# A change to a kernel

A Trainium2 kernel in Tile. Each change is traced through the code before it is run; then its result is given, and at the end why.

## The inputs

The reference program's inputs, by name, type and shape:

~~~text
x: float32 [8, 512, 256]
cond_1024: float32 [8, 256]
mask_BxS_bk1: bool [8, 512]
L0_cond_Wq: float32 [256, 256]
L0_cond_bq: float32 [256]
L0_cond_Wk: float32 [256, 256]
L0_cond_bk: float32 [256]
L0_cond_Wv: float32 [256, 256]
L0_cond_bv: float32 [256]
L0_cond_Wo: float32 [256, 256]
L0_cond_bo: float32 [256]
L0_cond_Wln1: float32 [256, 512]
L0_cond_bln1: float32 [512]
L0_cond_Wln2: float32 [256, 512]
L0_cond_bln2: float32 [512]
L0_cond_W1: float32 [256, 1024]
L0_cond_b1: float32 [1024]
L0_cond_W2: float32 [1024, 256]
L0_cond_b2: float32 [256]
L1_cond_W_mod: float32 [256, 1536]
L1_cond_b_mod: float32 [1536]
L1_cond_W_qkv: float32 [256, 3072]
L1_cond_W_out: float32 [1024, 256]
L1_cond_b_out: float32 [256]
L1_cond_W1: float32 [256, 1024]
L1_cond_b1: float32 [1024]
L1_cond_W2: float32 [1024, 256]
L1_cond_b2: float32 [256]
L2_cond_qkv_w: float32 [768, 256]
L2_cond_qkv_b: float32 [768]
L2_cond_proj_w: float32 [256, 256]
L2_cond_proj_b: float32 [256]
L2_cond_fc1_w: float32 [1024, 256]
L2_cond_fc1_b: float32 [1024]
L2_cond_fc2_w: float32 [256, 1024]
L2_cond_fc2_b: float32 [256]
L2_cond_ada_w: float32 [1536, 256]
L2_cond_ada_b: float32 [1536]
L3_cond_norm1_w: float32 [256]
L3_cond_norm1_b: float32 [256]
L3_cond_norm2_w: float32 [256]
L3_cond_norm2_b: float32 [256]
L3_cond_adaln1_W: float32 [256, 768]
L3_cond_adaln1_b: float32 [768]
L3_cond_adaln2_W: float32 [256, 768]
L3_cond_adaln2_b: float32 [768]
L3_cond_in_proj_W: float32 [256, 1024]
L3_cond_conv_w: float32 [512, 1, 4]
L3_cond_conv_b: float32 [512]
L3_cond_x_proj_W: float32 [512, 80]
L3_cond_dt_proj_W: float32 [16, 512]
L3_cond_dt_proj_b: float32 [512]
L3_cond_A_log: float32 [512, 32]
L3_cond_Dp: float32 [512]
L3_cond_out_proj_W: float32 [512, 256]
L3_cond_w1: float32 [256, 384]
L3_cond_w2: float32 [256, 384]
L3_cond_w3: float32 [384, 256]
~~~

## The kernel

This version passes the check below. Parts that the changes do not touch are left out, as marked.

~~~python
from contextlib import ExitStack
import concourse.bass as bass
import concourse.tile as tile
from concourse import mybir
from concourse._compat import with_exitstack
F32 = mybir.dt.float32
U8 = mybir.dt.uint8
AF = mybir.ActivationFunctionType
ALU = mybir.AluOpType
AX = mybir.AxisListType
PSUM = bass.MemoryType.PSUM
B, L, D = 8, 512, 256
N_STATE, D_IN, DT_RANK = 32, 512, 16
N_Q, N_G = D_IN // 32, N_STATE // 4
NEG = 1.0e9
C_ID, C_MEAN, C_EM, C_E32, C_E64 = 0, 128, 256, 384, 896
C_BASE, C_END = 256, 1408
# ... lines 18 to 24 left out
VEC = {}
for _n, _k in _VECS:
    VEC[_n] = (sum(k for _, k in VEC.values()), _k)
N_VEC = sum(k for _, k in _VECS)
class Cfg:
    def __init__(self, layer, hd, pad, n_groups, eps, gelu, mods):
        self.layer, self.hd, self.pad, self.n_groups = layer, hd, pad, n_groups
        self.hpc = 128 // pad
        self.nh = 4 * self.hpc
        self.qscale = float(hd) ** -0.5
        self.eps, self.gelu = eps, gelu
        self.sh1, self.sc1, self.g1, self.sh2, self.sc2, self.g2 = mods
# ... lines 37 to 41 left out
def run_interleaved(*gens):
    live = list(gens)
    while live:
        live = [g for g in live if next(g, "end") != "end"]
def paced(gen, n, first=0):
    yield from (None for _ in range(first))
    turns = 0.0
    for _ in gen:
# ... lines 50 to 54 left out
def dit_mamba_kernel(ctx: ExitStack, tc: tile.TileContext, t, out):
    nc = tc.nc
    cpool = ctx.enter_context(tc.tile_pool(name="cpool", bufs=1))
    base = cpool.tile([128, C_BASE], F32, tag="base", name="base")
    nc.sync.dma_start(base, t["cst"][:, 0:C_BASE])
    ident = base[:, C_ID : C_ID + 128]
    mean_w = base[:, C_MEAN : C_MEAN + 128]
    vec = cpool.tile([128, N_VEC], F32, tag="vec", name="vec")
    nc.sync.dma_start(vec, t["vec"])
    eps_t = {}
    for e in (1e-5, 1e-6):
        eps_t[e] = cpool.tile([128, 1], F32, tag=f"eps{e}", name="eps_t")
        nc.vector.memset(eps_t[e], e)
    def vcol(name, i):
        o, k = VEC[name]
# ... lines 70 to 76 stand in the diff
    cT = cpool.tile([128, 2, B], F32, tag="cT", name="cT")
# ... lines 78 to 86 stand in the diff
            nc.tensor.matmul(mu, mean_w, x[:, k, :], start=k == 0, stop=k == 1)
        if fine:
            yield None
        h = hpool.tile([128, 2, L], F32, tag="h", name="h")
        nc.vector.tensor_tensor(h, x, mu[:, None, :].to_broadcast([128, 2, L]), ALU.subtract)
        yield None
        sq = tmp.tile([128, 2, L], F32, tag=sq_tag, name="sq")
        nc.scalar.activation(sq, h, AF.Square)
        if fine:
            yield None
        var = ps()
        for k in range(2):
            nc.tensor.matmul(var, mean_w, sq[:, k, :], start=k == 0, stop=k == 1)
        yield None
        r = tmp.tile([128, L], F32, tag="rstd", name="rstd")
        nc.scalar.activation(r, var, AF.Ln, bias=eps_t[eps])
        nc.scalar.activation(r, r, AF.Exp, scale=-0.5)
        yield None
        nc.gpsimd.tensor_tensor(h, h, r[:, None, :].to_broadcast([128, 2, L]), ALU.mult)
        for k in range(2):
            nc.gpsimd.tensor_scalar(h[:, k, :], h[:, k, :], sc(k), sh(k), ALU.mult, ALU.add)
        yield h
    def col(tile_, c0, b):
        return lambda k: tile_[:, c0 + k, b : b + 1]
# ... lines 111 to 132 stand in the diff
                nc.scalar.dma_start(
                    w, t[f"wmod{l}"][:, c0 : c0 + half * 128].rearrange("(k p) m -> p k m", p=128)
                )
                for m in range(half):
                    o = (i * half + m) * B
                    for k in range(2):
                        nc.tensor.matmul(
                            mp[:, o : o + B], w[:, k, m * 128 : (m + 1) * 128], src[:, k, :],
                            start=k == 0, stop=k == 1,
                        )
            o = VEC[f"bmod{l}"][0]
            nc.vector.tensor_tensor(
                modT[l],
                mp[:, 0 : n * B].rearrange("p (m b) -> p m b", b=B),
                vec[:, o : o + n, None].to_broadcast([128, n, B]),
                ALU.add,
            )
            for c0 in (0, 4) if l == 0 else (2, 8):
# ... lines 151 to 226 stand in the diff
                for g in range(cfg.n_groups):
                    units.append(Unit(len(units), cfg, b, g))
# ... lines 229 to 387 stand in the diff
                        ss[j], u.qT[r, c, qt * 128 : (qt + 1) * 128], u.kT[r, c, :], start=True, stop=True
                    )
                for j in range(4):
                    i = 32 * j + 17
                    nc.vector.tensor_reduce(
# ... lines 393 to 465 stand in the diff
            y = apool.tile([128, L], F32, tag="y", name="y")
            nc.scalar.activation(y, p, AF.Identity, bias=vcol(bias, m))
# ... lines 468 to 522 stand in the diff
        mh = mctx.enter_context(tc.tile_pool(name="mh", bufs=1))
        scr = mctx.enter_context(tc.tile_pool(name="scr", bufs=2, space=bass.MemoryType.DRAM))
        ps_m = mctx.enter_context(tc.tile_pool(name="ps_m", bufs=1, space=PSUM))
        def bank():
            return ps_m.tile([128, L], F32, tag="bank", name="bank")
        def load(name, shape, tag):
            w = mp_.tile(shape, F32, tag=tag, name="w_" + tag)
            nc.sync.dma_start(w, t[name].rearrange("(k p) m -> p k m", p=128))
            return w
        w_in = load("w_in", [128, 2, 1024], "w_in")
        w_x = load("w_x", [128, 4, 80], "w_x")
# ... lines 534 to 562 left out
        st = {}
        def chunks(n, product, take):
            for c in range(n):
                p = product(c)
                yield
                take(c, p)
                yield
        def dense(w, src, n_k):
            def product(c):
                p = bank()
                for k in range(n_k):
                    nc.tensor.matmul(
                        p, w[:, k, c * 128 : (c + 1) * 128], src[:, k, :], start=k == 0, stop=k == n_k - 1
                    )
                return p
            return product
# ... lines 579 to 585 stand in the diff
                ):
                    yield
                xp = mp_.tile([128, 4, L + 6], F32, tag="xp", name="xp")
                st["xp"] = xp
                nc.gpsimd.memset(xp[:, :, 0:3], 0.0)
                nc.gpsimd.memset(xp[:, :, L + 3 : L + 6], 0.0)
                zs = m2.tile([128, 4, L], F32, tag="zs", name="zs")
                st["zs", b] = zs
                yield from chunks(
                    8, dense(w_in, h, 2),
                    lambda c, p: nc.scalar.copy(xp[:, c, 3 : L + 3] if c < 4 else zs[:, c - 4, :], p),
# ... lines 597 to 626 left out
            def step(c):
                p = bank()
                nc.tensor.matmul(
                    p, w_dt[64:80, c * 128 : (c + 1) * 128], bcd[64:80, :], start=True, stop=True
                )
                return p
            p = step(0)
            yield
            for c in range(4):
# ... lines 636 to 655 left out
                for src, dst in ((dt, dt_s), (uc, ud_s)):
                    dst.append(scr.tile([128, L], F32, tag="du", name="du_s", bufs=16))
# ... lines 658 to 660 left out
        def post3(b, xs):
            x = st.pop(("x", b))
            def add(gate):
                def take(m, p):
                    nc.vector.scalar_tensor_tensor(
                        x[:, m, :], p, modT[3][:, gate + m, b : b + 1], x[:, m, :], ALU.mult, ALU.add
                    )
# ... lines 668 to 695 left out
        def recur(b, rev, ys):
            u, ud, dt_s, ud_s, bc_s = st.pop(("in", b, rev))
            def spread(q):
                rep = []
                for name, s in (("dtr", dt_s), ("ur", ud_s)):
                    rt = mp_.tile([128, L], F32, tag=name, name=name, bufs=2 if name == "ur" else 3)
                    src = s[q // 4][32 * (q % 4) : 32 * (q % 4) + 32, :]
# ... lines 703 to 708 left out
            src = bc_s.rearrange("(i g n) t -> i n g t", i=2, n=4)
# ... lines 710 to 725 left out
            def rows(q):
                return slice(32 * (q % 4), 32 * (q % 4) + 32)
# ... lines 728 to 747 left out
            def take(c):
                if rev:
                    nc.vector.tensor_tensor(ys[:, c, :], st["zs", b][:, c, :], yc[c], ALU.mult)
                else:
                    nc.scalar.copy(ys[:, c, :], yc[c])
            def sums(k):
# ... lines 754 to 762 left out
                for i in range(2):
                    nc.tensor.matmul(
                        yc[c][r, :], r32, h[:, i, :], start=False, stop=gp == n_p - 1 and i == 1,
                        tile_position=(0, r.start),
# ... lines 767 to 791 left out
        mctx.enter_context(
            tc.manual_schedule(
                engines={nc.tensor.engine, nc.vector.engine, nc.scalar.engine, nc.gpsimd.engine}
# ... lines 795 to 798 left out
        after = iter(())
# ... lines 800 to 810 left out
def _layout(i):
# ... lines 812 to 814 left out
    def pad_heads(w, axis, hd=16, pad=32):
# ... lines 816 to 831 left out
    q2 = a["L2_cond_qkv_w"].T
# ... lines 833 to 870 left out
    vec = np.zeros((128, N_VEC), f)
# ... lines 872 to 902 left out
~~~

## The check

Each version is built for the chip and then run in the instruction-level simulator with its race detector on. The run must end, and the outputs must be finite and agree with the reference within bounds. A version can fail by a data race, a semaphore race, a deadlock, NaN or inf, wrong values, a read of memory that it has not written, or a refusal by the build. The simulator fills memory that was never written with NaN and refuses most reads of bytes that still belong to an earlier tile. Tile gives a tile its slot at its first write; tiles of one tag take their slots in the order in which the code first writes them, while other ready work may be reordered; a deadlock over slots is found when the kernel is built.

## Change 1, to the kernel above

~~~diff
--- before.py
+++ after.py
@@ -70,7 +70,9 @@
         assert i < k
         return vec[:, o + i : o + i + 1]
     dram = ctx.enter_context(tc.tile_pool(name="dram", bufs=1, space=bass.MemoryType.DRAM))
-    x_mid = [dram.tile([D, L], F32, tag=f"xm{b}", name="x_mid") for b in range(B)]
+    x_mid = {
+        (l, b): dram.tile([D, L], F32, tag=f"xm{l}_{b}", name="x_mid") for l in range(3) for b in range(B)
+    }
     modT = []
     for l, n in enumerate((8, 12, 12, 12)):
         modT.append(cpool.tile([128, n, B], F32, tag=f"mod{l}", name="modT"))
@@ -78,9 +80,11 @@
     sT = cpool.tile([128, 2, B], F32, tag="sT", name="sT")
     sc3 = [cpool.tile([128, 2, B], F32, tag=f"sc3{i}", name="sc3") for i in range(2)]
     sh3 = [cpool.tile([128, 2, B], F32, tag=f"sh3{i}", name="sh3") for i in range(2)]
-    def use_exp_ln():
+    def use_exp_ln(pin=True):
         with tc.high_priority():
-            tc.keep_in_program_order(nc.scalar.preload_act_table_set("natural_log_exp_and_others"))
+            load = nc.scalar.preload_act_table_set("natural_log_exp_and_others")
+            if pin:
+                tc.keep_in_program_order(load)
     def layernorm(x, sc, sh, eps, hpool, tmp, ps, sq_tag="sq", fine=False):
         mu = ps()
         for k in range(2):
@@ -111,22 +115,19 @@
     with ExitStack() as actx:
         apool = actx.enter_context(tc.tile_pool(name="apool", bufs=1))
         a2 = actx.enter_context(tc.tile_pool(name="a2", bufs=2))
-        ps = actx.enter_context(tc.tile_pool(name="ps", bufs=8, space=PSUM))
-        def bank(name="bank"):
-            return ps.tile([128, L], F32, tag="s", name=name)
-        xb = [apool.tile([128, 2, L], F32, tag=f"x{b}", name="xt") for b in range(B)]
-        def load_x(b):
-            nc.sync.dma_start(
-                xb[b], t["xT"][:, b * L : (b + 1) * L].rearrange("(k p) n -> p k n", p=128)
-            )
+        ps = actx.enter_context(tc.tile_pool(name="ps", bufs=1, space=PSUM))
+        def score_bank():
+            return ps.tile([128, L], F32, tag="s", name="s", bufs=6)
+        def dense_bank():
+            return ps.tile([128, L], F32, tag="d", name="d")
         nc.sync.dma_start(cT, t["cT"].rearrange("(k p) n -> p k n", p=128))
         nc.scalar.activation(sT, cT, AF.Silu)
         use_exp_ln()
         def modulation(l):
             n = modT[l].shape[1]
-            mp = bank()
             src = cT if l == 0 else sT
             half = n // 2
+            mp = dense_bank()
             for i in range(2):
                 w = apool.tile([128, 2, half * 128], F32, tag="g", name="wmod")
                 c0 = i * half * 128
@@ -151,76 +152,107 @@
                 nc.vector.tensor_scalar(
                     modT[l][:, c0 : c0 + 2, :], modT[l][:, c0 : c0 + 2, :], 1.0, None, ALU.add
                 )
-        one17 = apool.tile([128, 1], F32, tag="one17", name="one17")
-        nc.vector.tensor_reduce(one17, ident.rearrange("p (j d) -> p d j", d=32)[:, 17, :], AX.X, ALU.add)
-        for l in (0, 2):
-            o, n = VEC[f"bk{l}"]
-            nc.vector.tensor_tensor(
-                vec[:, o : o + n], vec[:, o : o + n], one17.to_broadcast([128, n]), ALU.add
-            )
-        modulation(0)
-        load_x(0)
+        def late_modulations():
+            for l in range(1, 4):
+                modulation(l)
+            for i, (w, bias, s0, h0) in enumerate((("n1w", "n1b", 2, 0), ("n2w", "n2b", 8, 6))):
+                ow, ob = VEC[w][0], VEC[bias][0]
+                bw = vec[:, ow : ow + 2, None].to_broadcast([128, 2, B])
+                bb = vec[:, ob : ob + 2, None].to_broadcast([128, 2, B])
+                s = modT[3][:, s0 : s0 + 2, :]
+                nc.vector.tensor_tensor(sc3[i], s, bw, ALU.mult)
+                nc.vector.tensor_tensor(sh3[i], s, bb, ALU.mult)
+                nc.vector.tensor_tensor(sh3[i], sh3[i], modT[3][:, h0 : h0 + 2, :], ALU.add)
+        x_of = {}
+        def load_x(l, b):
+            x = apool.tile([128, 2, L], F32, tag="x", name="x", bufs=5)
+            src = x_mid[l - 1, b] if l else t["xT"][:, b * L : (b + 1) * L]
+            nc.sync.dma_start(x, src.rearrange("(k p) n -> p k n", p=128))
+            x_of[l, b] = x
         W = {}
+        def real(a):
+            return a.rearrange("p (h r) -> p h r", r=32)[:, :, 0:16]
         def load_attn(cfg, g=0):
             l = cfg.layer
-            n = 1536 if l == 1 else 1280
-            w = apool.tile([128, 2, n], F32, tag="wqkv", name="wqkv")
             src = t[f"wqkv{l}"].rearrange("(k p) m -> p k m", p=128)
-            for i in range(3):
-                o, m = i * 512, min(512, n - i * 512)
-                o_src = i * 1024 + g * 512 if l == 1 else o
-                nc.sync.dma_start(w[:, :, o : o + m], src[:, :, o_src : o_src + m])
-            W["qkv"] = w
-            if l != 1:
+            w = apool.tile([128, 2, 1536 if l == 1 else 768], F32, tag="wqkv", name="wqkv")
+            if l == 1:
+                for i in range(3):
+                    o = i * 1024 + g * 512
+                    nc.sync.dma_start(w[:, :, i * 512 : (i + 1) * 512], src[:, :, o : o + 512])
+            else:
+                for i in range(2):
+                    pad = a2.tile([128, 2, L], F32, tag="p", name="pad", bufs=4)
+                    nc.sync.dma_start(pad, src[:, :, i * 512 : (i + 1) * 512])
+                    for k in range(2):
+                        dst = w[:, k, i * 256 : (i + 1) * 256].rearrange("p (h r) -> p h r", r=16)
+                        nc.gpsimd.tensor_copy(dst, real(pad[:, k, :]))
+                nc.sync.dma_start(w[:, :, 512:768], src[:, :, 1024:1280])
                 bv = apool.tile([128, D], F32, tag="bv", name="bv")
                 nc.sync.dma_start(bv, t[f"bv{l}"].to_broadcast([128, D]))
                 W["bv"] = bv
+            W["qkv"] = w
         def load_out(cfg):
             l = cfg.layer
-            nco = 4 * cfg.n_groups
-            for name, shape, tag in (
-                (f"wo{l}", [128, nco, D], "wo"),
-                (f"w1{l}", [128, 2, 1024], "w1"),
-                (f"w2{l}", [128, 8, D], "w2"),
-            ):
+            wo = apool.tile([128, 8 if l == 1 else 2, D], F32, tag="wo", name="w_wo")
+            if l == 1:
+                nc.sync.dma_start(wo, t["wo1"].rearrange("(k p) m -> p k m", p=128))
+            else:
+                for k in range(2):
+                    for j in range(8):
+                        o = (8 * k + j) * 32
+                        nc.sync.dma_start(wo[16 * j : 16 * j + 16, k, :], t[f"wo{l}"][o : o + 16, :])
+            W["wo"] = wo
+            for name, shape, tag in ((f"w1{l}", [128, 2, 1024], "w1"), (f"w2{l}", [128, 8, D], "w2")):
                 w = apool.tile(shape, F32, tag=tag, name="w_" + tag)
                 nc.sync.dma_start(w, t[name].rearrange("(k p) m -> p k m", p=128))
                 W[tag] = w
+        load_x(0, 0)
         load_attn(CFGS[0])
-        acst = apool.tile([128, C_END - C_BASE], F32, tag="acst", name="acst")
-        nc.sync.dma_start(acst, t["cst"][:, C_BASE:C_END])
-        def cst(col0, i, n):
-            o = col0 - C_BASE + i
-            return acst[:, o : o + n]
-        for b in range(1, 3):
-            load_x(b)
+        modulation(0)
+        e64 = apool.tile([8, L], F32, tag="e64", name="e64")
+        nc.sync.dma_start(e64, t["cst"][0:8, C_E64:C_END])
+        e32 = a2.tile([128, 2, L], F32, tag="p", name="e32", bufs=4)
+        nc.sync.dma_start(e32[0:16, 0, :], t["cst"][0:16, C_E32:C_E64])
+        e16 = apool.tile([16, D], F32, tag="e16", name="e16")
+        nc.vector.tensor_copy(e16.rearrange("p (h r) -> p h r", r=16), real(e32[0:16, 0, :]))
+        load_x(0, 1)
         load_out(CFGS[0])
-        for b in range(3, B):
-            load_x(b)
-        for l in range(1, 4):
-            modulation(l)
-        for i, (w, bias, s0, h0) in enumerate((("n1w", "n1b", 2, 0), ("n2w", "n2b", 8, 6))):
-            ow, ob = VEC[w][0], VEC[bias][0]
-            bw = vec[:, ow : ow + 2, None].to_broadcast([128, 2, B])
-            bb = vec[:, ob : ob + 2, None].to_broadcast([128, 2, B])
-            s = modT[3][:, s0 : s0 + 2, :]
-            nc.vector.tensor_tensor(sc3[i], s, bw, ALU.mult)
-            nc.vector.tensor_tensor(sh3[i], s, bb, ALU.mult)
-            nc.vector.tensor_tensor(sh3[i], sh3[i], modT[3][:, h0 : h0 + 2, :], ALU.add)
+        pick = apool.tile([128, 64], F32, tag="pick", name="pick")
+        nc.vector.tensor_copy(pick.rearrange("p (h r) -> p h r", r=16), real(ident))
+        bqk = apool.tile([128, 4, 2], F32, tag="bqk", name="bqk")
+        bank0 = dense_bank()
+        for i, name in enumerate(("bq0", "bk0", "bq2", "bk2")):
+            o = VEC[name][0]
+            src = vec[:, o : o + 4].rearrange("p (k e) -> p e k", e=2)
+            for e in range(2):
+                nc.tensor.matmul(
+                    bank0[64 * e : 64 * e + 64, 2 * i : 2 * i + 2], pick, src[:, e, :], start=True, stop=True,
+                    tile_position=(0, 64 * e),
+                )
+        nc.vector.tensor_copy(bqk.rearrange("p i k -> p (i k)"), bank0[:, 0:8])
+        bqk_of = {0: (0, 1), 2: (2, 3)}
+        qts = [apool.tile([128, 4, L], F32, tag=f"qT{i}", name="qT") for i in range(2)]
+        kts = [apool.tile([128, 4, L], F32, tag=f"kT{i}", name="kT") for i in range(2)]
         vt = [apool.tile([128, 2048], F32, tag=f"vt{i}", name="vt") for i in range(2)]
+        one17 = apool.tile([128, 1], F32, tag="one17", name="one17")
+        nc.vector.tensor_reduce(one17, ident.rearrange("p (j d) -> p d j", d=32)[:, 17, :], AX.X, ALU.add)
+        def clear(i):
+            nc.gpsimd.memset(qts[i], 0.0)
+            nc.gpsimd.memset(kts[i], 0.0)
+            nc.gpsimd.tensor_scalar(kts[i], kts[i], one17, None, ALU.add)
+            nc.gpsimd.memset(vt[i], 0.0)
+            nc.gpsimd.memset(vt[i].rearrange("p (n d) -> p n d", d=32)[:, :, 16:17], 1.0)
         negp = [apool.tile([128, 4, 128], F32, tag=f"negp{i}", name="negp") for i in range(2)]
         for i in range(2):
+            clear(i)
             nc.gpsimd.memset(negp[i], 0.0)
-        def clear_v(v):
-            nc.gpsimd.memset(v, 0.0)
-            nc.gpsimd.memset(v.rearrange("p (n d) -> p n d", d=32)[:, :, 16:17], 1.0)
-        for i in range(2):
-            clear_v(vt[i])
         class Unit:
             def __init__(self, idx, cfg, b, g):
                 self.idx, self.cfg, self.b, self.g = idx, cfg, b, g
                 self.first = b == 0 and g == 0
                 self.last = b == B - 1 and g == cfg.n_groups - 1
+                self.ot = {}
         units = []
         for cfg in CFGS:
             for b in range(B):
@@ -229,159 +261,231 @@
         h_of = {}
         def rows(cfg, j):
             return slice(j * cfg.pad, (j + 1) * cfg.pad)
+        PASS, KEEP = "pass", "keep"
+        class Dense:
+            def __init__(self):
+                self.queues = [[], []]
+                self.turn, self.held, self.taking, self.fresh = 0, None, None, False
+            def take(self):
+                if self.taking:
+                    self.taking()
+                self.taking = None
+            def step(self, i):
+                q = self.queues[i]
+                while q:
+                    r = next(q[0], None)
+                    if r is None:
+                        q.pop(0)
+                        continue
+                    self.held = i if r is KEEP else None
+                    if r is PASS:
+                        return False
+                    if r is not KEEP:
+                        self.taking = r
+                    return True
+                return False
+            def product(self, own=None):
+                self.take()
+                if own and self.held is None:
+                    self.taking = own()
+                    return None
+                if self.held is not None:
+                    self.step(self.held)
+                else:
+                    first = self.turn
+                    self.turn = 1 - first
+                    if not self.step(first):
+                        self.step(1 - first)
+                return own
+            def finish(self, i):
+                while self.queues[i]:
+                    self.take()
+                    if self.held is not None:
+                        self.step(self.held)
+                    elif not self.step(i) and self.queues[i]:
+                        self.step(1 - i)
+                self.take()
+        dense = Dense()
+        def normed(x, sc, sh, eps):
+            mu = dense_bank()
+            for k in range(2):
+                nc.tensor.matmul(mu, mean_w, x[:, k, :], start=k == 0, stop=k == 1)
+            h = a2.tile([128, 2, L], F32, tag="h", name="h")
+            sq = apool.tile([128, 2, L], F32, tag="sq", name="sq")
+            def centre():
+                nc.vector.tensor_tensor(h, x, mu[:, None, :].to_broadcast([128, 2, L]), ALU.subtract)
+                nc.scalar.activation(sq, h, AF.Square)
+            yield centre
+            yield PASS
+            var = dense_bank()
+            for k in range(2):
+                nc.tensor.matmul(var, mean_w, sq[:, k, :], start=k == 0, stop=k == 1)
+            def scale():
+                r = apool.tile([128, L], F32, tag="rstd", name="rstd")
+                nc.scalar.activation(r, var, AF.Ln, bias=eps_t[eps])
+                nc.scalar.activation(r, r, AF.Exp, scale=-0.5)
+                nc.gpsimd.tensor_tensor(h, h, r[:, None, :].to_broadcast([128, 2, L]), ALU.mult)
+                for k in range(2):
+                    nc.gpsimd.tensor_scalar(h[:, k, :], h[:, k, :], sc(k), sh(k), ALU.mult, ALU.add)
+            yield scale
+            yield PASS
+            yield PASS
+            yield h
+        def plain(w, o, src, n):
+            p = dense_bank()
+            for k in range(n):
+                nc.tensor.matmul(p, w[:, k, o : o + 128], src[:, k, :], start=k == 0, stop=k == n - 1)
+            return p
         def prep(u):
             cfg, b, l = u.cfg, u.b, u.cfg.layer
+            if u.g == 0:
+                mod = modT[l]
+                for h in normed(x_of[l, b], col(mod, cfg.sc1, b), col(mod, cfg.sh1, b), cfg.eps):
+                    if callable(h) or h is PASS:
+                        yield h
+                h_of[b] = h
             if l == 1 or (u.first and l > 0):
                 load_attn(cfg, u.g)
-            if u.g == 0:
-                mod = modT[l]
-                for h in layernorm(xb[b], col(mod, cfg.sc1, b), col(mod, cfg.sh1, b), cfg.eps, a2, apool, bank):
-                    yield
-                h_of[b] = h
+            nxt = units[u.idx + 1] if u.idx + 1 < len(units) else None
+            if nxt and nxt.g == 0 and (nxt.cfg.layer, nxt.b) not in x_of:
+                load_x(nxt.cfg.layer, nxt.b)
             h = h_of[b]
             w = W["qkv"]
-            u.qT = a2.tile([128, 4, L], F32, tag="qT", name="qT")
-            u.kT = a2.tile([128, 4, L], F32, tag="kT", name="kT")
+            i2 = u.idx % 2
+            if l == 2 and b < 2:
+                clear(i2)
+            u.qT, u.kT = qts[i2], kts[i2]
+            u.v = vt[i2].rearrange("p (t h d) -> p t h d", t=4, d=cfg.pad)
+            if l == 1:
+                for c in range(4):
+                    p = plain(w, c * 128, h, 2)
+                    yield lambda: nc.vector.tensor_scalar(u.qT[:, c, :], p, cfg.qscale, None, ALU.mult)
+                    p = plain(w, 512 + c * 128, h, 2)
+                    yield lambda: nc.scalar.copy(u.kT[:, c, :], p)
+                for tt in range(4):
+                    p = dense_bank()
+                    for k in range(2):
+                        nc.tensor.matmul(
+                            p, h[:, k, tt * 128 : (tt + 1) * 128], w[:, k, 1024:1536], start=k == 0, stop=k == 1
+                        )
+                    yield lambda: nc.scalar.copy(u.v[:, tt, :, :], p.rearrange("p (h d) -> p h d", d=64))
+                return
             if l == 2:
-                m8 = a2.tile([128, L], U8, tag="m8", name="m8")
+                m8 = apool.tile([128, L], U8, tag="m8", name="m8")
                 nc.sync.dma_start(m8, t["mask"][:, b * L : (b + 1) * L].to_broadcast([128, L]))
                 mq = apool.tile([128, L], F32, tag="mq", name="mq")
                 nc.gpsimd.tensor_scalar(mq, m8, cfg.qscale, 0.0, ALU.mult, ALU.add)
-                mk = apool.tile([1, L], F32, tag="mk", name="mk")
-                nc.gpsimd.tensor_scalar(mk, m8[0:1, :], -1.0, NEG / cfg.qscale, ALU.add, ALU.mult)
-            for c in range(4):
-                pp = []
+                mk = apool.tile([4, L], F32, tag="mk", name="mk")
+                nc.gpsimd.tensor_scalar(mk, m8[0:4, :], -1.0, NEG / cfg.qscale, ALU.add, ALU.mult)
+                for c in range(4):
+                    nc.sync.dma_start(u.qT[16:128:32, c, :], mq[0:4, :])
+                    nc.sync.dma_start(u.kT[16:128:32, c, :], mk)
+            iq, ik = bqk_of[l]
+            def place(dst, k, src):
+                for e in range(2):
+                    for j in range(4):
+                        o = 64 * e + 16 * j
+                        nc.sync.dma_start(dst[32 * j : 32 * j + 16, 2 * k + e, :], src[o : o + 16, :])
+            for k in range(2):
+                p = plain(w, k * 128, h, 2)
+                def queries():
+                    qs = a2.tile([128, L], F32, tag="qks", name="qs", bufs=2)
+                    if l == 0:
+                        nc.vector.tensor_scalar(qs, p, bqk[:, iq, k : k + 1], cfg.qscale, ALU.add, ALU.mult)
+                    else:
+                        nc.vector.scalar_tensor_tensor(qs, p, bqk[:, iq, k : k + 1], mq, ALU.add, ALU.mult)
+                    place(u.qT, k, qs)
+                yield queries
+                p = plain(w, 256 + k * 128, h, 2)
+                def keys():
+                    ks = a2.tile([128, L], F32, tag="qks", name="ks", bufs=2)
+                    nc.scalar.activation(ks, p, AF.Identity, bias=bqk[:, ik, k : k + 1])
+                    place(u.kT, k, ks)
+                yield keys
+            for half in range(2):
+                p = dense_bank()
                 for i in range(2):
-                    p = bank()
-                    pp.append(p)
-                    o = i * 512 + c * 128
-                    masked = l == 2 and i == 1
-                    for k in range(2):
-                        nc.tensor.matmul(
-                            p, w[:, k, o : o + 128], h[:, k, :],
-                            start=k == 0, stop=k == 1 and not masked,
-                        )
-                    if masked:
-                        nc.tensor.matmul(p, cst(C_EM, 0, 128)[0:1, :], mk, start=False, stop=True)
-                pq, pk = pp
-                if l == 0:
-                    nc.vector.tensor_scalar(
-                        u.qT[:, c, :], pq, vcol("bq0", c), cfg.qscale, ALU.add, ALU.mult
-                    )
-                elif l == 1:
-                    nc.vector.tensor_scalar(u.qT[:, c, :], pq, cfg.qscale, None, ALU.mult)
-                else:
-                    nc.vector.scalar_tensor_tensor(
-                        u.qT[:, c, :], pq, vcol("bq2", c), mq, ALU.add, ALU.mult
-                    )
-                if l == 1:
-                    nc.scalar.copy(u.kT[:, c, :], pk)
-                else:
-                    nc.scalar.activation(u.kT[:, c, :], pk, AF.Identity, bias=vcol(f"bk{l}", c))
-                yield
-            v = vt[u.idx % 2]
-            if l == 2 and b < 2:
-                clear_v(v)
-            u.v = v.rearrange("p (t h d) -> p t h d", t=4, d=cfg.pad)
-            nv = 512 if l == 1 else 256
-            for half in range(2):
-                for i in range(2):
-                    p = bank()
                     tt = half * 2 + i
                     for k in range(2):
                         nc.tensor.matmul(
-                            p[:, 0:nv], h[:, k, tt * 128 : (tt + 1) * 128], w[:, k, 1024 : 1024 + nv],
+                            p[:, i * 256 : (i + 1) * 256], h[:, k, tt * 128 : (tt + 1) * 128], w[:, k, 512:768],
                             start=k == 0, stop=k == 1,
                         )
-                    pv = p[:, 0:nv].rearrange("p (h d) -> p h d", d=cfg.hd)
-                    if l == 1:
-                        nc.scalar.copy(u.v[:, tt, :, :], pv)
-                    else:
-                        nc.vector.tensor_tensor(
-                            u.v[:, tt, :, 0 : cfg.hd], pv,
-                            W["bv"].rearrange("p (h d) -> p h d", d=cfg.hd), ALU.add,
-                        )
-                yield
-        ot_of = {}
+                yield lambda: nc.vector.tensor_tensor(
+                    u.v[:, 2 * half : 2 * half + 2, :, 0:16],
+                    p.rearrange("p (t h d) -> p t h d", t=2, d=16),
+                    W["bv"].rearrange("p (h d) -> p h d", d=16)[:, None, :, :].to_broadcast([128, 2, 16, 16]),
+                    ALU.add,
+                )
+        def out_tile():
+            return a2.tile([128, L], F32, tag="ot", name="ot", bufs=12)
         def attend_q(u):
             cfg, nh = u.cfg, u.cfg.nh
-            ot = a2.tile([128, 4, L], F32, tag="ot", name="ot", bufs=3)
-            ot_of[u.b, u.g] = ot
             negm = a2.tile([128, 4, nh], F32, tag="negm", name="negm")
-            sums = a2.tile([128, 4, nh], F32, tag="sums", name="sums")
-            turn, weigh = [], []
-            def transposes(pr):
-                pt = a2.tile([128, 2, L], F32, tag="p", name="pt", bufs=4)
-                for jj in range(2):
-                    tp = bank("tp")
+            u.sums = a2.tile([128, 4, nh], F32, tag="sums", name="sums", bufs=4)
+            pr, pt, o = {}, {}, {}
+            def scores(it):
+                c, qt = divmod(it, 4)
+                ss = [score_bank() for _ in range(2)]
+                for j in range(2):
+                    r = rows(cfg, j)
+                    nc.tensor.matmul(
+                        ss[j], u.qT[r, c, qt * 128 : (qt + 1) * 128], u.kT[r, c, :], start=True, stop=True
+                    )
+                return ss
+            def weights(it, ss):
+                c, qt = divmod(it, 4)
+                pr[it] = a2.tile([128, 2, L], F32, tag="p", name="pr", bufs=4)
+                for j in range(2):
+                    h = 2 * c + j
+                    nm = negm[:, qt, h : h + 1]
+                    nc.vector.tensor_reduce(nm, ss[j], AX.X, ALU.max, negate=True)
+                    nc.scalar.activation(
+                        pr[it][:, j, :], ss[j], AF.Exp, bias=nm, accum_out=u.sums[:, qt, h : h + 1]
+                    )
+            def turned(it):
+                pt[it] = a2.tile([128, 2, L], F32, tag="p", name="pt", bufs=4)
+                p = pr.pop(it)
+                for j in range(2):
+                    tp = score_bank()
                     for kt in range(4):
                         sl = slice(kt * 128, (kt + 1) * 128)
-                        nc.tensor.transpose(tp[:, sl], pr[:, jj, sl], ident)
-                    nc.vector.tensor_copy(pt[:, jj, :], tp)
-                return pt
-            def weighted(c, j0, qt, o, pt):
+                        nc.tensor.transpose(tp[:, sl], p[:, j, sl], ident)
+                    nc.vector.tensor_copy(pt[it][:, j, :], tp)
+            def weigh(it):
+                c, qt = divmod(it, 4)
+                if qt == 0:
+                    o[c] = ps.tile([128, L], F32, tag="o", name="o")
+                p = pt.pop(it)
                 for kt in range(4):
-                    for jj in range(2):
+                    for j in range(2):
                         nc.tensor.matmul(
-                            o[rows(cfg, j0 + jj), qt * 128 : (qt + 1) * 128],
-                            u.v[:, kt, c * cfg.hpc + j0 + jj, :],
-                            pt[:, jj, kt * 128 : (kt + 1) * 128],
-                            start=kt == 0, stop=kt == 3,
+                            o[c][rows(cfg, j), qt * 128 : (qt + 1) * 128], u.v[:, kt, c * 2 + j, :],
+                            p[:, j, kt * 128 : (kt + 1) * 128], start=kt == 0, stop=kt == 3,
                         )
-                if qt == 3 and j0 + 2 == cfg.hpc:
-                    nc.scalar.copy(ot[:, c, :], o)
-            def advance(n_turn, n_weigh):
-                while len(turn) > n_turn:
-                    *at, pr = turn.pop(0)
-                    weigh.append((*at, transposes(pr)))
-                while len(weigh) > n_weigh:
-                    weighted(*weigh.pop(0))
-            for c in range(4):
-                o = bank("o")
-                for j0 in range(0, cfg.hpc, 2):
-                    h0 = c * cfg.hpc + j0
-                    for qt in range(4):
-                        ss = [bank("s") for _ in range(2)]
-                        for jj in range(2):
-                            r = rows(cfg, j0 + jj)
-                            nc.tensor.matmul(
-                                ss[jj], u.qT[r, c, qt * 128 : (qt + 1) * 128], u.kT[r, c, :],
-                                start=True, stop=True,
-                            )
-                        pr = a2.tile([128, 2, L], F32, tag="p", name="pr", bufs=4)
-                        for jj in range(2):
-                            h = h0 + jj
-                            nm = negm[:, qt, h : h + 1]
-                            nc.vector.tensor_reduce(nm, ss[jj], AX.X, ALU.max, negate=True)
-                            nc.scalar.activation(
-                                pr[:, jj, :], ss[jj], AF.Exp, bias=nm, accum_out=sums[:, qt, h : h + 1]
-                            )
-                        advance(0, 1)
-                        turn.append((c, j0, qt, o, pr))
-                        yield
-            advance(0, 0)
-            rec = a2.tile([128, 4, nh], F32, tag="rec", name="rec")
-            nc.vector.reciprocal(rec, sums)
-            p = bank()
-            for qt in range(4):
-                nc.tensor.matmul(
-                    p[0:nh, qt * 128 : (qt + 1) * 128], rec[:, qt, :], ident, start=True, stop=True
-                )
-            recT = apool.tile([nh, L], F32, tag="y", name="recT")
-            nc.vector.tensor_copy(recT, p[0:nh, :])
-            yield
-            for c in range(4):
-                p = bank()
-                nc.tensor.matmul(p, cst(C_E64, c * 128, 128)[0:nh, :], recT, start=True, stop=True)
-                nc.vector.tensor_tensor(ot[:, c, :], ot[:, c, :], p, ALU.mult)
-                yield
+                if qt == 3:
+                    u.ot[c] = out_tile()
+                    nc.scalar.copy(u.ot[c], o[c])
+            for it in range(18):
+                if it < 16:
+                    ss = scores(it)
+                    dense.take()
+                    weights(it, ss)
+                    dense.product()
+                    dense.take()
+                if 0 <= it - 1 < 16:
+                    turned(it - 1)
+                if it >= 2:
+                    weigh(it - 2)
+                if it < 17:
+                    dense.product()
         def attend_k(u):
             cfg = u.cfg
-            ot = a2.tile([128, 4, L], F32, tag="ot", name="ot", bufs=3)
-            ot_of[u.b, u.g] = ot
-            q2 = {}
-            def largest(c, qt):
-                ss = [bank("s") for _ in range(4)]
+            q2, o = {}, {}
+            u.s16 = a2.tile([16, L], F32, tag="s16", name="s16")
+            def largest(n):
+                c, qt = divmod(n, 4)
+                ss = [score_bank() for _ in range(4)]
                 for j in range(4):
                     r = rows(cfg, j)
                     nc.tensor.matmul(
@@ -393,73 +497,67 @@
                         negp[c % 2][:, qt, i : i + 1], ss[j], AX.X, ALU.max, negate=True
                     )
             def extend(c):
-                p = bank()
+                p = dense_bank()
                 for qt in range(4):
                     nc.tensor.transpose(p[:, qt * 128 : (qt + 1) * 128], negp[c % 2][:, qt, :], ident)
                 q2[c] = a2.tile([128, L], F32, tag="q2", name="q2")
-                nc.vector.tensor_tensor(q2[c], u.qT[:, c, :], p, ALU.add)
-            def scores(c, kt):
-                ss = [bank("st") for _ in range(4)]
+                return lambda: nc.vector.tensor_tensor(q2[c], u.qT[:, c, :], p, ALU.add)
+            def weigh(c, kt, pt):
+                if kt == 0:
+                    o[c] = ps.tile([128, L], F32, tag="o", name="o")
+                for j in range(4):
+                    nc.tensor.matmul(
+                        o[c][rows(cfg, j), :], u.v[:, kt, c * 4 + j, :], pt[j // 2][:, j % 2, :],
+                        start=kt == 0, stop=kt == 3
+                    )
+                if kt < 3:
+                    return
+                ot = out_tile()
+                nc.scalar.copy(ot, o[c])
+                if c % 2 == 0:
+                    u.ot[c // 2] = out_tile()
+                for j in range(4):
+                    d = 64 * (c % 2) + 16 * j
+                    nc.sync.dma_start(u.ot[c // 2][d : d + 16, :], ot[32 * j : 32 * j + 16, :])
+                nc.sync.dma_start(u.s16[4 * c : 4 * c + 4, :], ot[16:128:32, :])
+            for n in range(5):
+                largest(n)
+                dense.product()
+                dense.fresh = False
+            own = dense.product(lambda: extend(0))
+            while own:
+                own = dense.product(own)
+            dense.take()
+            late = None
+            for n in range(16):
+                c, i = divmod(n, 4)
+                ss = [score_bank() for _ in range(4)]
                 for j in range(4):
                     r = rows(cfg, j)
                     nc.tensor.matmul(
-                        ss[j], u.kT[r, c, kt * 128 : (kt + 1) * 128], q2[c][r, :], start=True, stop=True
+                        ss[j], u.kT[r, c, i * 128 : (i + 1) * 128], q2[c][r, :], start=True, stop=True
                     )
+                dense.take()
                 pt = [a2.tile([128, 2, L], F32, tag="p", name="pt", bufs=4) for _ in range(2)]
-                for j in range(4):
+                for j in range(3):
                     nc.scalar.activation(pt[j // 2][:, j % 2, :], ss[j], AF.Exp)
-                return pt
-            def weigh(c, kt, o, pt):
-                for j in range(4):
-                    nc.tensor.matmul(
-                        o[rows(cfg, j), :], u.v[:, kt, c * 4 + j, :], pt[j // 2][:, j % 2, :],
-                        start=kt == 0, stop=kt == 3
-                    )
-                if kt == 3:
-                    nc.scalar.copy(ot[:, c, :], o)
-            def divide(c):
-                p = bank()
-                for qt in range(4):
-                    sl = slice(qt * 128, (qt + 1) * 128)
-                    nc.tensor.transpose(p[:, sl], ot[:, c, sl], ident)
-                rec = a2.tile([128, 16], F32, tag="rec", name="rec")
-                nc.vector.reciprocal(rec, p.rearrange("p (n d) -> p n d", d=32)[:, :, 16])
-                yield
-                wide = a2.tile([128, 16, 32], F32, tag="wide", name="wide")
-                nc.gpsimd.tensor_copy(wide, rec[:, :, None].to_broadcast([128, 16, 32]))
-                p = bank()
-                for qt in range(4):
-                    nc.tensor.transpose(
-                        p[:, qt * 128 : (qt + 1) * 128], wide[:, 4 * qt : 4 * qt + 4, :], ident
-                    )
-                nc.vector.tensor_tensor(ot[:, c, :], ot[:, c, :], p, ALU.mult)
-                yield
-            for qt in range(4):
-                largest(0, qt)
-                yield
-            extend(0)
-            late, dividing = None, iter(())
-            for c in range(4):
-                o = bank("o")
-                for i in range(4):
-                    pt = scores(c, i)
-                    if c < 3:
-                        largest(c + 1, i)
-                    if late:
-                        weigh(*late)
-                    late = c, i, o, pt
-                    next(dividing, None)
-                    yield
-                if c < 3:
-                    extend(c + 1)
-                weigh(*late)
-                late = None
-                dividing = divide(c)
-            yield from dividing
-        def attend(u):
-            return attend_q(u) if u.cfg.layer == 1 else attend_k(u)
+                if i == 3 and c < 3:
+                    own = lambda c=c: extend(c + 1)
+                own = dense.product(own)
+                if own:
+                    while own:
+                        own = dense.product(own)
+                dense.take()
+                nc.scalar.activation(pt[1][:, 1, :], ss[3], AF.Exp)
+                if n + 5 < 16:
+                    largest(n + 5)
+                if late:
+                    weigh(*late)
+                late = c, i, pt
+                dense.product()
+            weigh(*late)
         def residual(cfg, b, m, p, bias, gate):
-            x = xb[b]
+            x = x_of[cfg.layer, b]
             if gate is None:
                 nc.vector.scalar_tensor_tensor(x[:, m, :], p, vcol(bias, m), x[:, m, :], ALU.add, ALU.add)
                 return
@@ -468,55 +566,95 @@
             nc.vector.scalar_tensor_tensor(
                 x[:, m, :], y, modT[cfg.layer][:, gate + m, b : b + 1], x[:, m, :], ALU.mult, ALU.add
             )
-        def post(u):
+        def long_product(w, m, srcs, per):
+            p = dense_bank()
+            n = len(srcs)
+            for c in range(n):
+                nc.tensor.matmul(
+                    p, w[:, c, m * 128 : (m + 1) * 128], srcs[c], start=c == 0, stop=c == n - 1
+                )
+                if c % per == per - 1 and c < n - 1:
+                    yield KEEP
+            yield p
+        def post(pair):
+            u = pair[-1]
             cfg, b, l = u.cfg, u.b, u.cfg.layer
             wo, w1, w2 = W["wo"], W["w1"], W["w2"]
-            nco = 4 * cfg.n_groups
+            if l == 1:
+                for v in pair:
+                    rec = a2.tile([128, 4, 8], F32, tag="rec", name="rec")
+                    nc.vector.reciprocal(rec, v.sums)
+                    p = dense_bank()
+                    for qt in range(4):
+                        nc.tensor.matmul(
+                            p[0:8, qt * 128 : (qt + 1) * 128], rec[:, qt, :], ident, start=True, stop=True
+                        )
+                    rt = apool.tile([16, L], F32, tag="recT", name="recT")
+                    yield lambda: nc.vector.tensor_copy(rt[0:8, :], p[0:8, :])
+                    for c in range(4):
+                        p = dense_bank()
+                        nc.tensor.matmul(p, e64[:, c * 128 : (c + 1) * 128], rt[0:8, :], start=True, stop=True)
+                        yield lambda: nc.vector.tensor_tensor(v.ot[c], v.ot[c], p, ALU.mult)
+            else:
+                rt = apool.tile([16, L], F32, tag="recT", name="recT")
+                nc.vector.reciprocal(rt, u.s16)
+                for k in range(2):
+                    p = dense_bank()
+                    nc.tensor.matmul(p, e16[:, k * 128 : (k + 1) * 128], rt, start=True, stop=True)
+                    yield lambda: nc.vector.tensor_tensor(u.ot[k], u.ot[k], p, ALU.mult)
+            srcs = [v.ot[c] for v in pair for c in sorted(v.ot)]
             for m in range(2):
-                p = bank()
-                for c in range(nco):
-                    nc.tensor.matmul(
-                        p, wo[:, c, m * 128 : (m + 1) * 128], ot_of[b, c // 4][:, c % 4, :],
-                        start=c == 0, stop=c == nco - 1,
-                    )
-                residual(cfg, b, m, p, f"bo{l}", cfg.g1)
-            yield
+                for p in long_product(wo, m, srcs, 2):
+                    if p is KEEP:
+                        yield p
+                yield lambda: residual(cfg, b, m, p, f"bo{l}", cfg.g1)
             mod = modT[l]
-            for h in layernorm(xb[b], col(mod, cfg.sc2, b), col(mod, cfg.sh2, b), cfg.eps, a2, apool, bank):
-                yield
-            p2 = [bank("p2") for _ in range(2)]
-            for half in range(2):
-                g = apool.tile([128, 4, L], F32, tag="g", name="g")
-                for i in range(4):
-                    c = half * 4 + i
-                    p = bank()
-                    for k in range(2):
-                        nc.tensor.matmul(
-                            p, w1[:, k, c * 128 : (c + 1) * 128], h[:, k, :], start=k == 0, stop=k == 1
-                        )
-                    nc.scalar.activation(g[:, i, :], p, cfg.gelu, bias=vcol(f"b1{l}", c))
-                use_exp_ln()
-                yield
-                for m in range(2):
-                    for c in range(4):
-                        nc.tensor.matmul(
-                            p2[m], w2[:, half * 4 + c, m * 128 : (m + 1) * 128], g[:, c, :],
-                            start=half == 0 and c == 0, stop=half == 1 and c == 3,
-                        )
-                yield
+            yield PASS
+            for h in normed(x_of[l, b], col(mod, cfg.sc2, b), col(mod, cfg.sh2, b), cfg.eps):
+                if callable(h) or h is PASS:
+                    yield h
+            g = apool.tile([128, 8, L], F32, tag="g", name="g")
+            for c in range(8):
+                p = plain(w1, c * 128, h, 2)
+                if c % 2:
+                    yield lambda: nc.scalar.activation(g[:, c, :], p, AF.Identity, bias=vcol(f"b1{l}", c))
+                else:
+                    yield lambda: nc.vector.tensor_scalar(g[:, c, :], p, vcol(f"b1{l}", c), None, ALU.add)
+            while not dense.fresh:
+                yield PASS
+            nc.scalar.activation(g, g, cfg.gelu)
+            use_exp_ln(pin=False)
+            yield PASS
+            yield PASS
             for m in range(2):
-                residual(cfg, b, m, p2[m], f"b2{l}", cfg.g2)
-            if l == 2:
-                nc.sync.dma_start(x_mid[b].rearrange("(k p) n -> p k n", p=128), xb[b])
+                for p in long_product(w2, m, [g[:, c, :] for c in range(8)], 2):
+                    if p is KEEP:
+                        yield p
+                yield lambda: residual(cfg, b, m, p, f"b2{l}", cfg.g2)
+            nc.sync.dma_start(x_mid[l, b].rearrange("(k p) n -> p k n", p=128), x_of.pop((l, b)))
             if u.last and l < 2:
                 load_out(CFGS[l + 1])
-        run_interleaved(prep(units[0]))
-        done = iter(())
-        for i, u in enumerate(units):
-            ahead = prep(units[i + 1]) if i + 1 < len(units) else iter(())
-            run_interleaved(done, attend(u), ahead)
-            done = post(u) if u.g == u.cfg.n_groups - 1 else iter(())
-        run_interleaved(done)
+        with tc.manual_schedule(
+            engines={
+                nc.tensor.engine, nc.vector.engine, nc.scalar.engine, nc.gpsimd.engine, nc.sync.engine
+            }
+        ):
+            dense.queues[1].append(prep(units[0]))
+            dense.finish(1)
+            late_modulations()
+            pair = []
+            for i, u in enumerate(units):
+                if i + 1 < len(units):
+                    dense.queues[1].append(prep(units[i + 1]))
+                dense.fresh, dense.turn = True, 1
+                (attend_q if u.cfg.layer == 1 else attend_k)(u)
+                dense.finish(1)
+                pair.append(u)
+                if u.g == u.cfg.n_groups - 1:
+                    dense.queues[0].append(post(pair))
+                    pair = []
+            dense.fresh = True
+            dense.finish(0)
     with ExitStack() as mctx:
         mp_ = mctx.enter_context(tc.tile_pool(name="mp", bufs=1))
         m2 = mctx.enter_context(tc.tile_pool(name="m2", bufs=2))
@@ -579,7 +717,7 @@
         def prep3(b, rev):
             if not rev:
                 x = mp_.tile([128, 2, L], F32, tag="x", name="x", bufs=2)
-                nc.sync.dma_start(x, x_mid[b].rearrange("(k p) n -> p k n", p=128))
+                nc.sync.dma_start(x, x_mid[2, b].rearrange("(k p) n -> p k n", p=128))
                 st["x", b] = x
                 for h in layernorm(
                     x, col(sc3[0], 0, b), col(sh3[0], 0, b), 1e-5, mh, mh, bank, "g3", fine=True
~~~

### Trace

**Step 1: hunks in order.**
- `x_mid` becomes a dict over (layer, b), in DRAM.
- `use_exp_ln` gets `pin`.
- PSUM: tag "s" with 6 banks, "d" with 1, "o" with 1.
- `late_modulations` becomes a function. `x_of` tiles share tag "x", bufs=5.
- `load_attn` packs q/k weights through tag "p"; `load_out` packs `wo`.
- New e64, e16, pick, bqk; fixed `qts`, `kts`, `vt`; `clear`.
- New `Dense` with two queues, `PASS`, `KEEP`, `held`, `fresh`. `normed`, `prep`, `attend_q`, `attend_k` and `post` are rewritten around it.
- New tags "ot" (12), "s16" (2), "sums" (4), "qks" (2).
- The driver runs under `manual_schedule` over tensor, vector, scalar, gpsimd and sync.
- `prep3` reads `x_mid[2, b]`.

**Step 2: space.** PSUM: 6+1+1 = 8 banks, the full 8.
SBUF bytes per partition in apool: x 20480, g 16384, wqkv 12288, bv 1024, wo+w1+w2 24576, e64 2048, e16 1024, pick 256, bqk 32, qT+kT 32768, vt 16384, one17 32, negp 4096, sq 4096, rstd 2048, m8 512, mq 2048, mk 2048, recT 2048, y 2048. That is 146240.
In a2: p 16384, h 8192, qks 4096, ot 24576, negm 256, sums 512, rec 256, q2 4096, s16 4096, making 208704.
cpool without vec: 1024 + 1408 + 64 + 64 + 256 + 64 = 2880. The total is 211584, against about 208 KiB (the Trainium skill, SBUF). That leaves about 1,200 bytes, or about 300 columns, for `vec`. `_VECS` is left out; the printed names alone need far fewer. No refusal is shown.

**Step 3: packed constants.** `pick` keeps columns 32h+r with r<16, 64 in all. The matmul puts them at partitions 64e to 64e+63, and the two values of e fill all 128 partitions of `bank0[:, 0:8]` before the copy. Each group is one matmul with start=True. A later start clears written bits in the bank but not data, as the Trainium skill's PSUM page states, so nothing is lost. `place` sends o = 64e+16j to chunk 2k+e, rows 32j; head 8k+4e+j belongs there. Packed `wo` uses the same head order. Correct.

**Step 4: mask and maximum rows.** Row 17 of each head in kT is 1 through `one17`, and `negp` column 32j+17 adds the negated maximum to q2. In layer 2, row 16 holds mq against mk, product (m-1)*NEG for a valid query. The value's column 16 is 1, so `ot[16:128:32]` gives the sums. Units 24 and 25 clear both buffer pairs again after layer 1. This agrees with the mathematics.

**Step 5: bank "d".** Could a second "d" tile be written before the reader of the first is issued? `product` begins with `self.take()`, and `finish` also takes before each step. A held accumulation makes `product(own)` step only `self.held`. Lambdas run before their generator resumes, so `p` and `c` are current. No cycle arises here.

**Step 6: tag "p".** In `attend_q` at the first product, pr[it], pr[it-1] and pt[it-2] are live: three of four. A `pad` from `load_attn` takes the fourth and its copies are issued at once, before the next pad. `attend_k` holds two late and two new tiles. This fits.

**Step 7: who moves queue 0, and when?** The driver sets `dense.fresh, dense.turn = True, 1` before every attention. In `attend_k` the first trip is `largest(0)`, `dense.product()`, `dense.fresh = False`.
Inside that product, `held` is None, first = 1 and turn becomes 0. Then `if not self.step(first)` steps queue 1. Its head is `prep(units[i+1])`, freshly started with g == 0 for layer 0. `normed` issues the mean matmuls and yields `centre`, so `step(1)` returns True. `step(0)` is not called, and fresh becomes False.

**Step 8: what does post need?** After the eight w1 products it runs `while not dense.fresh: yield PASS`. For post(0), queued after attend(0):
- attend(1): product 0 goes to prep(2). Later products give post(0) its 2 + 2 + 2 + 8 = 14 steps. The attention has more than 35 product calls and prep takes about 8, so post(0) reaches the loop with fresh False and passes.
- attend(2): fresh is True only across product 0, which steps prep(3) and returns True. Product 1 steps queue 0 with fresh False: PASS.
- attend(3) to attend(7): the same arithmetic, since turn is reset to 1 each time.

Could `held` be 0 at the start of an attention and force a step? In layer 0, `srcs` has length 2, so `c % per == per - 1 and c < n - 1` is never true for wo, and w2 lies beyond the loop. `finish(1)` may step queue 0, but fresh is already False then. So post(0) cannot leave the loop in layer 0, and post(1) and later stand behind it. Only `attend_q`, at unit 8, leaves fresh True.

**Step 9: slots of "x".** x(0,0) and x(0,1) are loaded at the start. prep(1) loads x2, prep(2) loads x3, and prep(3) in attend(2) loads x4: five tiles. prep(4), in attend(3), reaches `load_x(nxt.cfg.layer, nxt.b)` for x5, a sixth. No slot is released: x0's last uses are the final `residual` and the `x_mid[0, 0]` store in post(0), which is issued only from unit 8 on. That store is on sync, behind the x5 load in program order, and sync is in `manual_schedule`. The x5 load waits for x0's release, and x0's release waits for instructions behind the load. prep(5)'s `mean_w` matmul on x5 likewise stands ahead of post(0)'s w2 matmuls on tensor. This is a closed cycle.

**Step 10: a second consequence.** s16 has 2 slots. post(0) read s16(0), but post(1) never starts, so s16(1) and s16(2) stay live. attend(3)'s first `u.s16` DMA needs a third slot, another cycle in the same unit. "ot" would run out later too.

**Step 11: the rest.** Layer 1 stays at 12 "ot" tiles: post(b) needs 18 steps to finish wo, and `attend_q` offers 33 product calls, of which prep takes 12. `x_mid[2, b]` has its writer in post. The unpinned table load is in the `manual_schedule` region, which lists scalar, so it keeps its written place behind the Gelu.

**Step 12: forecast.** The cycle over "x" follows from counts fixed at trace time and holds on every schedule, because all five engines keep program order. The unseen `vec` width is a weaker risk. The build should report a deadlock over slots.

Verdict before the run: it deadlocks (chance of passing: 6 in 100).

### Result

The version deadlocked.

~~~text
DeadlockException: Deadlock detected!
Tile x_2437 (needed by I-2438, InstDMACopy from kernel.py::170) is waiting for a slot of tag 'x' (without tag= or offset=, a tile's tag is its name) of pool 'apool' (bufs=5); all of that tag's slots are held by x_114, x_1228, x_158, x_1812, x_497.
Tile qs_2494 (needed by I-2495, InstTensorScalarPtr from kernel.py::394) is waiting for a slot of tag 'qks' of pool 'a2' (bufs=2); all of that tag's slots are held by ks_2476, qs_2442.
Tile d_2522 (needed by I-2523, InstMatmult from kernel.py::337) is waiting for a slot of tag 'd' (without tag= or offset=, a tile's tag is its name) of pool 'ps' (bufs=1); all of that tag's slots are held by d_2491.
If the tiles on a line above must be live at the same time, raise bufs= for their tag or give some of them another tag.
  line 1036, in kernel: with tile.TileContext(nc) as tc:
~~~

## Trying a fix

Steps 7 to 9 found it. x_2437, waiting in `apool`, is the sixth of 5 "x" tiles. qs_2494, with both "qks" slots held, and d_2522, behind d_2491, queue after it. The repair must keep `fresh` True across several turns of queue 0, including a late layer 1 post.

~~~diff
--- before.py
+++ after.py
@@ -524,5 +524,4 @@
                 largest(n)
                 dense.product()
-                dense.fresh = False
             own = dense.product(lambda: extend(0))
             while own:
@@ -531,4 +530,5 @@
             late = None
             for n in range(16):
+                dense.fresh = n < 8
                 c, i = divmod(n, 4)
                 ss = [score_bank() for _ in range(4)]
~~~

Product 1 now reaches a waiting post with `fresh` True, so the store of x(u-2) leaves five "x" tiles. Closing after the five `largest` trips would be too early in unit 25: the last layer 1 post still has one w1 product to issue; the scores loop's first trip issues it. "s16" then needs two slots and "ot" at most twelve. The risks are the tight count of turns and the unseen `vec` width. Chance of passing: 66 in 100.

The patched version passed the check.

The build ended and the outputs agreed, so the slot cycle is cured in the simulator's check; the patched version was not run on a chip. It gives up a gate confined to the `largest` trips, so a Gelu can fall among the exponentials. "several turns of queue 0" asks too much: one open turn suffices for a waiting post. Neither edit ran alone, so the need for an opening as late as `n < 8` in unit 25 is not proven.

## Why change 1 failed

A generator that waits on a flag moves only if its queue is stepped while the flag is set, and every tile its tail still reads keeps its slot. The rule comes from `while not dense.fresh`, the turn counter and the build's refusal. Before the change `post` had no gate, and `xb` gave each of the eight x tiles a tag of its own, so no load waited for an earlier tile's store.

On a chip. The build stops while the instructions are being ordered, so no program exists and nothing reaches a chip.

The trace in hindsight. The trace's forecast was right, and steps 7 to 9 decided it. One wording in step 1 is false: "ot" and "sums" are not new tags, since the old `attend_q` had both, and their `bufs` rise, from 3 to 12 and from 2 to 4. The recount agrees on 14 steps before the gate, 33 product calls in `attend_q`, 18 steps to finish wo, and 211584 bytes before `vec`.

The second fault, "s16" in step 10, follows from the code but the message does not list it. In the patched version `post(0)` passes the gate in attend(2), and `post(1)` reads its `s16` before attend(3) needs the slot. Step 2 left the width of `vec` open; the pass shows that it does not stop the patched version.

To carry over. When a generator waits on a flag that is open for only some turns, run the turn counter by hand to see whether its queue is ever stepped while the flag is set. Then count the tiles that its unreached tail keeps live against `bufs`.
